# Reordering of the second half's instruction streams across PE, ACT, DVE and Pool, with the PSUM ring order and the root-spread semaphore adjusted to match

A Trainium2 kernel in raw Bass, reviewed for correctness before it was run.

## The reference

~~~python
import numpy as np
import jax
import jax.numpy as jnp
def _softmax(x, axis=-1):
    return jax.nn.softmax(x, axis=axis)
def _gelu(x):
    return jax.nn.gelu(x, approximate=True)
def _silu(x):
    return jax.nn.silu(x)
def _sigmoid(x):
    return jax.nn.sigmoid(x)
def _layernorm(x, axis=-1, eps=1e-05):
    m = jnp.mean(x, axis=axis, keepdims=True)
    v = jnp.var(x, axis=axis, keepdims=True)
    return (x - m) / jnp.sqrt(v + eps)
def _scatter_add(tgt, idx, src, axis=0):
    return tgt.at[idx].add(src)
def _segment_sum(src, seg, n):
    return jax.ops.segment_sum(src, seg, n)
kernel_name = 'mk_metaformer_d1_conv_nhwc128_r4_08b6ea'
def setup_inputs(seed: int=0):
    np.random.seed(seed)
    _w = jnp.asarray
    def _rec_inputs():
        import jax
        import jax.numpy as jnp
        _gk = jax.random.key(seed)
        x = -0.000125 + 0.9999 * jax.random.normal(jax.random.fold_in(_gk, 1), (1, 128, 128, 32), jnp.float32)
        return x
    x = _rec_inputs()
    def _L0_conv_setup():
        import jax, jax.numpy as jnp
        import numpy as np
        D_PAIR = 32
        C = 32
        LN_EPS = 1e-05
        def _layernorm(x, w, b):
            m = jnp.mean(x, axis=-1, keepdims=True)
            v = jnp.var(x, axis=-1, keepdims=True)
            return (x - m) * jax.lax.rsqrt(v + LN_EPS) * w + b
        key = jax.random.key(seed)
        ks = jax.random.split(key, 12)
        B, N = (1, 128)
        Z_raw = jax.random.normal(ks[0], (B, N, N, D_PAIR), dtype=jnp.float32)
        Z_mask_row = jnp.ones((B, N, N), dtype=jnp.float32)
        s = 1.0 / np.sqrt(D_PAIR)
        return {'Z_raw': Z_raw, 'Z_mask_row': Z_mask_row, 'ln1_w': jnp.ones((D_PAIR,), jnp.float32), 'ln1_b': jnp.zeros((D_PAIR,), jnp.float32), 'lrp_w': jax.random.normal(ks[1], (2 * C, D_PAIR), jnp.float32) * s, 'lrp_b': jnp.zeros((2 * C,), jnp.float32), 'gate_w': jax.random.normal(ks[2], (2 * C, D_PAIR), jnp.float32) * (0.02 * s), 'gate_b': jnp.ones((2 * C,), jnp.float32), 'og_w': jax.random.normal(ks[3], (D_PAIR, D_PAIR), jnp.float32) * (0.02 * s), 'og_b': jnp.ones((D_PAIR,), jnp.float32), 'ln2_w': jnp.ones((C,), jnp.float32), 'ln2_b': jnp.zeros((C,), jnp.float32), 'op_w': jax.random.normal(ks[4], (D_PAIR, D_PAIR), jnp.float32) * (0.02 * s), 'out_bias': jnp.zeros((D_PAIR,), jnp.float32)}
    _L0_conv_all = _L0_conv_setup()
    _L0_conv_in = {k: v for k, v in _L0_conv_all.items() if k in ('Z_mask_row', 'ln1_w', 'ln1_b', 'lrp_w', 'lrp_b', 'gate_w', 'gate_b', 'og_w', 'og_b', 'ln2_w', 'ln2_b', 'op_w', 'out_bias')}
    del _L0_conv_all
    def _L0_ffn_setup():
        import jax, jax.numpy as jnp
        import numpy as np
        B, N, D, C, E, K = (8, 2048, 32, 32, 8, 2)
        key = jax.random.key(seed)
        k0, k1, k2 = jax.random.split(key, 3)
        x = jax.random.normal(k0, (B, N, D), dtype=jnp.float32)
        router_w = jax.random.normal(k1, (D, E), dtype=jnp.float32) * 0.05
        router_b = jnp.zeros((E,), dtype=jnp.float32)
        expert_w = jax.random.normal(k2, (E, D, C), dtype=jnp.float32) * (1.0 / np.sqrt(D))
        expert_b = jnp.zeros((E, C), dtype=jnp.float32)
        return {'x': x, 'router_w': router_w, 'router_b': router_b, 'expert_w': expert_w, 'expert_b': expert_b}
    _L0_ffn_all = _L0_ffn_setup()
    _L0_ffn_in = {k: v for k, v in _L0_ffn_all.items() if k in ('router_w', 'router_b', 'expert_w', 'expert_b')}
    del _L0_ffn_all
    return {'x': x, 'L0_conv_Z_mask_row': _L0_conv_in['Z_mask_row'], 'L0_conv_ln1_w': _L0_conv_in['ln1_w'], 'L0_conv_ln1_b': _L0_conv_in['ln1_b'], 'L0_conv_lrp_w': _L0_conv_in['lrp_w'], 'L0_conv_lrp_b': _L0_conv_in['lrp_b'], 'L0_conv_gate_w': _L0_conv_in['gate_w'], 'L0_conv_gate_b': _L0_conv_in['gate_b'], 'L0_conv_og_w': _L0_conv_in['og_w'], 'L0_conv_og_b': _L0_conv_in['og_b'], 'L0_conv_ln2_w': _L0_conv_in['ln2_w'], 'L0_conv_ln2_b': _L0_conv_in['ln2_b'], 'L0_conv_op_w': _L0_conv_in['op_w'], 'L0_conv_out_bias': _L0_conv_in['out_bias'], 'L0_ffn_router_w': _L0_ffn_in['router_w'], 'L0_ffn_router_b': _L0_ffn_in['router_b'], 'L0_ffn_expert_w': _L0_ffn_in['expert_w'], 'L0_ffn_expert_b': _L0_ffn_in['expert_b']}
def reference(x, L0_conv_Z_mask_row, L0_conv_ln1_w, L0_conv_ln1_b, L0_conv_lrp_w, L0_conv_lrp_b, L0_conv_gate_w, L0_conv_gate_b, L0_conv_og_w, L0_conv_og_b, L0_conv_ln2_w, L0_conv_ln2_b, L0_conv_op_w, L0_conv_out_bias, L0_ffn_router_w, L0_ffn_router_b, L0_ffn_expert_w, L0_ffn_expert_b):
    import jax
    import jax.numpy as jnp
    def _L0_conv_ref(Z_raw, Z_mask_row, ln1_w, ln1_b, lrp_w, lrp_b, gate_w, gate_b, og_w, og_b, ln2_w, ln2_b, op_w, out_bias):
        import jax, jax.numpy as jnp
        import numpy as np
        D_PAIR = 32
        C = 32
        LN_EPS = 1e-05
        def _layernorm(x, w, b):
            m = jnp.mean(x, axis=-1, keepdims=True)
            v = jnp.var(x, axis=-1, keepdims=True)
            return (x - m) * jax.lax.rsqrt(v + LN_EPS) * w + b
        z = _layernorm(Z_raw, ln1_w, ln1_b)
        g = jax.nn.sigmoid(z @ gate_w.T + gate_b)
        proj = (z @ lrp_w.T + lrp_b) * Z_mask_row[..., None] * g
        left, right = jnp.split(proj, 2, axis=-1)
        tri = jnp.einsum('bikc,bjkc->bijc', left, right)
        go = jax.nn.sigmoid(tri @ og_w.T + og_b)
        z2 = _layernorm(tri, ln2_w, ln2_b) @ op_w.T
        return tri + go * (z2 + out_bias)
    def _L0_ffn_ref(x, router_w, router_b, expert_w, expert_b):
        import jax, jax.numpy as jnp
        import numpy as np
        B, N, D, C, E, K = (8, 2048, 32, 32, 8, 2)
        router_probs = jax.nn.softmax(x @ router_w + router_b, axis=-1)
        top_p, top_i = jax.lax.top_k(router_probs, K)
        top_p = top_p / jnp.sum(top_p, axis=-1, keepdims=True)
        expert_out = jnp.einsum('bnd,edc->bnec', x, expert_w) + expert_b
        gathered = jnp.take_along_axis(expert_out, top_i[..., None], axis=2)
        return jnp.einsum('bnk,bnkc->bnc', top_p, gathered)
    def _gn(v, G=32, eps=1e-05):
        B_, H_, W_, C_ = v.shape
        g = v.reshape(B_, H_, W_, G, C_ // G)
        m = jnp.mean(g, axis=(1, 2, 4), keepdims=True)
        s = jnp.var(g, axis=(1, 2, 4), keepdims=True)
        return ((g - m) / jnp.sqrt(s + eps)).reshape(v.shape)
    def _ln_c(v, eps=1e-06):
        m = jnp.mean(v, axis=-1, keepdims=True)
        s = jnp.var(v, axis=-1, keepdims=True)
        return (v - m) / jnp.sqrt(s + eps)
    def _ln_t(v, eps=1e-05):
        m = jnp.mean(v, axis=-1, keepdims=True)
        s = jnp.var(v, axis=-1, keepdims=True)
        return (v - m) / jnp.sqrt(s + eps)
    def _to_tokens(v):
        B_, H_, W_, C_ = v.shape
        return v.reshape(B_, H_ * W_, C_)
    def _from_tokens(t, like):
        return t.reshape(like.shape)
    x = x + _L0_conv_ref(_ln_c(x), L0_conv_Z_mask_row, L0_conv_ln1_w, L0_conv_ln1_b, L0_conv_lrp_w, L0_conv_lrp_b, L0_conv_gate_w, L0_conv_gate_b, L0_conv_og_w, L0_conv_og_b, L0_conv_ln2_w, L0_conv_ln2_b, L0_conv_op_w, L0_conv_out_bias)
    t = _to_tokens(x)
    t = t + _L0_ffn_ref(_ln_t(t), L0_ffn_router_w, L0_ffn_router_b, L0_ffn_expert_w, L0_ffn_expert_b)
    x = _from_tokens(t, x)
    return x
_drawn_inputs = setup_inputs
def setup_inputs(seed=0):
    import zlib
    import numpy as np
    out = dict(_drawn_inputs(seed))
    spreads = {'L0_conv_Z_mask_row': (1.0, 0.2),
     'L0_conv_ln1_w': (1.0, 0.2),
     'L0_conv_ln1_b': (0.0, 0.1),
     'L0_conv_lrp_b': (0.0, 0.1),
     'L0_conv_gate_b': (1.0, 0.2),
     'L0_conv_og_b': (1.0, 0.6),
     'L0_conv_ln2_w': (1.0, 0.6),
     'L0_conv_ln2_b': (0.0, 2.0),
     'L0_conv_out_bias': (0.0, 0.592),
     'L0_ffn_router_b': (0.0, 0.1),
     'L0_ffn_expert_b': (0.0, 0.8)}
    factors = {'L0_conv_gate_w': 5.398, 'L0_conv_og_w': 22.866, 'L0_conv_op_w': 8.0}
    for name, (base, spread) in spreads.items():
        noise = np.random.default_rng([zlib.crc32(name.encode()), seed]).standard_normal(out[name].shape)
        drawn = base * np.exp(spread * noise) if base else spread * noise
        out[name] = jnp.asarray(drawn.astype(out[name].dtype))
    for name, factor in factors.items():
        out[name] = (out[name] * factor).astype(out[name].dtype)
    return out
~~~

## The kernel before

This version passed the check below.

Parts that the change does not touch are left out, as marked.

~~~python
from contextlib import ExitStack
import concourse.bass as bass
from concourse import mybir
P = 128
N = 128
C = 32
E = 8
R = P // C
F1 = 4 * C
G = 8
JG = N // G
W = JG * C
CH = JG // R
PARTS = 3
HG = G // 2
WARM = 9
STAY_WARM = 12
LN_C_EPS = 1e-6
LN_EPS = 1e-5
ALU = mybir.AluOpType
ACT = mybir.ActivationFunctionType
F32 = mybir.dt.float32
BF16 = mybir.dt.bfloat16
I32 = mybir.dt.int32
AX_X = mybir.AxisListType.X
HEAD = [("centre", P), ("z_scale", 1), ("z_bias", 1)]
NORM = [("ident", P), ("slot_mean", C), ("slot_first", P)]
EARLY = [("w1", F1), ("b1", F1), ("ln1_w", 1), ("ln1_b", 1), ("against_first", P), ("first", P)]
LATE = [("mask", N), ("w4", R * 2 * C), ("router", R * E), ("expert", 2 * C), ("expert_b", 2 * C),
        ("ln2_w", 1), ("ln2_b", 1), ("og_b", 1), ("out_b", 1), ("sel", 2 * R * P), ("slot", P),
        ("slot_bias", HG * C)]
CHOICE = [("pairs", P), ("versus", P), ("from_second", 1), ("beats", C), ("parts", PARTS * P)]
# ... lines 33 to 38 left out
def bass_metaformer(nc, x_F, head, norm, early, late, choice, out):
# ... lines 40 to 44 left out
    with ExitStack() as ctx:
        def sb(name, width, dt=F32):
            return ctx.enter_context(nc.sbuf_tensor(name, [P, width], dt))
        def sem(name):
            return ctx.enter_context(nc.semaphore(name))
        def grid(ap, inner=C):
            return ap.rearrange("p (j c) -> p j c", c=inner)
        ps = ctx.enter_context(nc.psum_tensor("ps", [P, 8, 512], F32))
# ... lines 53 to 94 left out
        def ecp(name):
            a, w = ecol[name]
            return early_sb[:, a:a + w]
        def lcp(name):
            a, w = lcol[name]
            return late_sb[:, a:a + w]
# ... lines 101 to 199 left out
        block = ctx.enter_context(nc.Block())
        def prod(slot, n):
            return (prod1, work)[slot][:, n * W:(n + 1) * W]
        POOL_N = [0, 2, 5]
        VECTOR_N = [n for n in range(2 * R) if n not in POOL_N]
# ... lines 205 to 213 left out
            return parts[h][:, part * W:(part + 1) * W]
        def col(tile, g):
            return tile[:, g * W:(g + 1) * W]
        def square_home(g):
            return col(gates, g % 4)
        def x1_square_home(g):
            homes = (rootT[0][:, :], logitF[1][:, :], w1[:, :], rootF[0][:, :])
            return col(ring, g) if g < HG else homes[g % HG]
        def by_chunk(tile, inner):
            return tile.rearrange("p (q g x) -> p g q x", q=CH, g=HG, x=C)[:, :, :, 0:inner]
        def by_group(tile, inner):
            return tile.rearrange("p (g q x) -> p g q x", g=HG, q=CH, x=inner)
        RING = [("t", 0), ("t", 1), ("g", 0), ("t", 2), ("t", 3), ("g", 1), ("g", 2), ("g", 3), ("root", 0), ("g", 4),
                ("g", 5), ("z", 0), ("z", 1), ("z", 2), ("z", 3), ("var", 0), ("logit", 0), ("root", 1),
                ("p", 0), ("p", 1), ("p", 2), ("p", 3), ("std", 0), ("wins", 0), ("back", 0), ("lead", 0), ("g", 6),
                ("g", 7), ("z", 4), ("z", 5), ("z", 6), ("z", 7), ("w", 0), ("var", 1), ("logit", 1), ("w", 1),
                ("w", 2), ("w", 3), ("std", 1), ("p", 4), ("p", 5), ("p", 6), ("p", 7), ("wins", 1), ("back", 1),
                ("lead", 1), ("y", 0), ("y", 1), ("w", 4), ("w", 5), ("y", 2), ("y", 3), ("w", 6), ("w", 7), ("y", 4),
                ("y", 5), ("y", 6), ("y", 7)]
        HELD = 4
        BY_VECTOR = [1, 3, 6, 7]
        CLOSED_BY_VECTOR = [1, 3, 7]
        X1_COPIED_BY_VECTOR = [1, 3, 5]
        def ring_bank(job):
            return ps[:, RING.index(job) % 4, :]
        def turn_bank(g):
            return ring_bank(("t", g)) if g < HG else ps[:, HELD + g % HG, :]
        def ring_wait(eng, job):
            k = RING.index(job)
            if k < 4:
                return
            kind, n = RING[k - 4]
            if kind == "t":
                if n in BY_VECTOR:
                    eng.wait_ge(s_f4v, BY_VECTOR.index(n) + 1)
                else:
                    eng.wait_ge(s_f4, copied_by_scalar(n))
                return
            if kind == "z":
                x1_copied(eng, n)
                return
            done = {"g": s_gs, "root": s_rf, "var": s_sf, "std": s_r5, "logit": s_lf,
                    "p": s_cmp, "wins": s_rm, "back": s_r2f, "lead": s_gap, "w": s_wf, "y": s_yf}[kind]
            eng.wait_ge(done, n + 1)
        def x1_copied(eng, *groups):
            by_vector = [sum(n <= g for n in X1_COPIED_BY_VECTOR) for g in groups if g in X1_COPIED_BY_VECTOR]
            by_scalar = [sum(n <= g and n not in X1_COPIED_BY_VECTOR for n in range(G))
                         for g in groups if g not in X1_COPIED_BY_VECTOR]
            if by_vector:
                eng.wait_ge(s_zfv, max(by_vector))
# ... lines 264 to 275 left out
        HN = N // 2
# ... lines 277 to 291 left out
        MASKED_BY_VECTOR = [3, 7, 11, 15]
        VAR_BANK, ROOT_BANK, W1_BANK = 4, 6, 5
        STD_BANK = [5, 7]
# ... lines 295 to 328 left out
        def _(pool):
# ... lines 330 to 339 left out
            pool.wait_ge(s_late, 16)
            pool.tensor_scalar(w4in[:, :], lcp("w4")[:, P:2 * P], lcp("ln2_w"), None, ALU.mult).then_inc(s_p2, 1)
            def masked(u):
                if u in MASKED_BY_VECTOR:
# ... lines 344 to 356 left out
            def residual(g):
                triF_ready(pool, g)
                pool.wait_ge(s_x[g], 16)
                pool.tensor_tensor(col(xi, g), col(xi, g), col(triF, g), ALU.add).then_inc(s_resp, 1)
            def closed(g):
                pool.wait_ge(s_ug, g + 1)
                pool.wait_ge(s_resp, g + 1)
# ... lines 364 to 378 left out
            centred4(6)
            closed(0)
            centred4(7)
            closed(2)
            for g in range(4, G):
                residual(g)
            root_of_each(0)
            for g in range(4, G - 1):
                closed(g)
            def product(g, *numbers):
                for n in numbers:
                    a = POOL_N.index(n)
                    if a == 0:
                        wait(pool, s_y, g - 1)
                    pool.wait_ge(s_wc, len(POOL_N) * g + (a + 1))
                    pool.wait_ge(s_xr[g // 2][token_of(n)], 16 * R)
                    pool.tensor_tensor(prod(g % 2, n), wcopy[:, a * W:(a + 1) * W], xrep(g, token_of(n)),
                                       ALU.mult).then_inc(s_pp, 1)
            product(0, *POOL_N)
            root_of_each(1)
            for g in range(1, G):
                product(g, *POOL_N)
        @block.scalar
        def _(act):
            def load_roots():
                act.activation(warm_root[:, :], eps[:, :], ACT.Sqrt)
            def load_gates():
                act.activation(warm_root[:, :], eps[:, :], ACT.Sigmoid)
            def x_square(g):
                act.wait_ge(s_az, g + 1)
                act.activation(col(triF, g), ps[:, x_bank(g), :], ACT.Square).then_inc(s_asq, 1)
            def x_std(h):
                act.wait_ge(s_av, h + 1)
                act.activation(stdF[h][:, :], ps[:, VAR_BANK, :], ACT.Sqrt, bias=eps1[:, :],
                               scale=1.0 + LN_EPS).then_inc(s_as, 1)
            def x_root_copy(h):
                act.wait_ge(s_art, h + 1)
                act.activation(rootF[h][:, :], ps[:, ROOT_BANK, :], ACT.Copy).then_inc(s_arf, 1)
            def gate(u):
                act.wait_ge(s_proj, u + 1)
# ... lines 419 to 437 left out
            for b in range(0, 8, 2):
                act.wait_ge(s_tri, b + 1)
                for to, product in zip(tri_channels(b), product_channels(b)):
                    act.activation(to, product, ACT.Copy).then_inc(s_trs, 1)
            def triF_copy(g):
                act.wait_ge(s_t4, g + 1)
                act.activation(col(triF, g), turn_bank(g), ACT.Copy).then_inc(s_f4, 1)
            def square4(g):
                act.wait_ge(s_cen, g + 1)
                act.activation(square_home(g), square_home(g), ACT.Square).then_inc(s_tsq, 1)
            def out_gate(g):
                act.wait_ge(s_g, g + 1)
                act.activation(col(xk, g), ring_bank(("g", g)), ACT.Sigmoid, bias=lcp("og_b")).then_inc(s_gs, 1)
            def tri_std(h):
                act.wait_ge(s_tvar, HG * (h + 1))
                act.activation(std[:, h * HN:(h + 1) * HN], ssum[:, h * HN:(h + 1) * HN], ACT.Sqrt,
                               bias=eps[:, :], scale=1.0 / C).then_inc(s_tstd, 1)
            def root_copy(h):
                act.wait_ge(s_rt, h + 1)
                act.activation(rootF[h][:, :], ring_bank(("root", h)), ACT.Copy).then_inc(s_rf, 1)
            def x1_square(g):
                act.wait_ge(s_z, g + 1)
                act.activation(x1_square_home(g), ring_bank(("z", g)), ACT.Square).then_inc(s_q5, 1)
            def x1_copy(g):
                act.wait_ge(s_z, g + 1)
                act.activation(col(triF, g), ring_bank(("z", g)), ACT.Copy).then_inc(s_zf, 1)
            def x1_std(h):
                act.wait_ge(s_v5, h + 1)
                act.activation(stdF[h][:, :], ring_bank(("var", h)), ACT.Sqrt, bias=eps[:, :]).then_inc(s_sf, 1)
            def logit_copy(h):
                act.wait_ge(s_l, h + 1)
                act.activation(logitF[h][:, :], ring_bank(("logit", h)), ACT.Copy).then_inc(s_lf, 1)
            def root_back_copy(h):
                act.wait_ge(s_r2, h + 1)
                act.activation(root2F[h][:, :], ring_bank(("back", h)), ACT.Copy).then_inc(s_r2f, 1)
            def probabilities(h):
                act.wait_ge(s_gap, h + 1)
                act.activation(weight[h][:, :], weight[h][:, :], ACT.Sigmoid).then_inc(s_sig, 1)
            def round_part(h, part):
                act.wait_ge(s_rem[h], part + 1)
                act.activation(weight_part(h, part), weight[h][:, :], ACT.Copy).then_inc(s_part[h], 1)
            def w3_copy(g):
                act.wait_ge(s_wt, g + 1)
                act.activation(col(w3F, g), ring_bank(("w", g)), ACT.Copy).then_inc(s_wf, 1)
            def weights_copy(g, a):
                act.wait_ge(s_wb, 8 * g + (POOL_N[a] + 1))
                wait(act, s_pp, len(POOL_N) * g + (a + 1 - len(POOL_N)))
                act.activation(wcopy[:, a * W:(a + 1) * W], ps[:, HELD + POOL_N[a] % 4, :], ACT.Copy)\
                   .then_inc(s_wc, 1)
            triF_copy(0)
            square4(0)
            triF_copy(2)
            out_gate(0)
            square4(1)
            out_gate(1)
            square4(2)
            square4(3)
# ... lines 495 to 500 left out
            square4(5)
            out_gate(2)
            out_gate(3)
            out_gate(4)
            square4(6)
            out_gate(5)
            load_roots()
            x1_square(0)
            square4(7)
            x1_square(1)
            x1_copy(0)
            x1_square(2)
            x1_square(3)
            x1_copy(2)
            tri_std(1)
            x1_std(0)
            root_copy(1)
            logit_copy(0)
            load_gates()
            out_gate(6)
            root_back_copy(0)
            probabilities(0)
            out_gate(7)
            load_roots()
            round_part(0, 0)
            x1_square(4)
            round_part(0, 1)
            x1_copy(4)
            x1_square(5)
            round_part(0, 2)
            x1_square(6)
            x1_copy(6)
            w3_copy(0)
            x1_square(7)
            x1_copy(7)
            weights_copy(0, 0)
            weights_copy(0, 1)
            x1_std(1)
            w3_copy(1)
            weights_copy(0, 2)
            logit_copy(1)
            w3_copy(2)
            w3_copy(3)
            weights_copy(1, 0)
            weights_copy(1, 1)
            root_back_copy(1)
            weights_copy(1, 2)
            load_gates()
            probabilities(1)
            weights_copy(2, 0)
            weights_copy(2, 1)
            round_part(1, 0)
            weights_copy(2, 2)
            round_part(1, 1)
            weights_copy(3, 0)
            round_part(1, 2)
            weights_copy(3, 1)
            weights_copy(3, 2)
            w3_copy(4)
            w3_copy(5)
            for g in range(4, G):
                for a in range(len(POOL_N)):
                    weights_copy(g, a)
                if g == 4:
                    w3_copy(6)
                    w3_copy(7)
        @block.tensor
        def _(pe):
            def keep_warm(bank, count):
                for _ in range(count):
                    pe.matmul(ps[:, bank, :], ones_b[:, :], warm[:, :], start=True, stop=True)
            pe.wait_ge(s_ones, 2)
            keep_warm(6, WARM)
            def centre_x(g):
# ... lines 575 to 577 left out
                if 4 <= g < G - 1:
                    pe.wait_ge(s_azc, g - 3)
                pe.matmul(ps[:, x_bank(g), :], centre, col(xi, g), start=True, stop=True).then_inc(s_az, 1)
            def x_variance(h):
                if h == 0:
# ... lines 583 to 586 left out
                for g in range(HG):
                    m = pe.matmul(ps[C * g:C * g + C, VAR_BANK, :], ncp("slot_mean"), col(triF, HG * h + g),
                                  start=True, stop=True)
                m.then_inc(s_av, 1)
            def x_turn_std(h):
# ... lines 592 to 602 left out
            def x_spread(h):
# ... lines 604 to 608 left out
                for g in range(HG):
                    rows = slice(C * g, C * g + C)
                    pe.matmul(ps[:, spread_bank(HG * h + g), :], ncp("slot_first")[rows, :], rootF[h][rows, :],
                              start=True, stop=True).then_inc(s_arb, 1)
            def first_weights():
                pe.wait_ge(s_lnb, 2)
                pe.wait_ge(s_arp, 1)
                pe.matmul(ps[:, W1_BANK, 0:F1], ecp("against_first"), w1in[:, :], start=True, stop=False)
                pe.matmul(ps[:, W1_BANK, 0:F1], lnb[:, :], ecp("w1"), start=False, stop=True).then_inc(s_brow, 1)
            def project(u):
                if u < 4:
# ... lines 620 to 652 left out
            for to, left, right in ((ps[:, 3, 0:P], centre, w4in[:, :]),
                                    (ps[:, 3, P:P + 1], lcp("w4")[:, P:2 * P], lcp("ln2_b")),
                                    (ps[:, 2, 0:2 * C], ecp("against_first"), lcp("expert"))):
                pe.matmul(to, left, right, start=True, stop=True).then_inc(s_brow, 1)
            keep_warm(0, 4)
            pe.wait_ge(s_lr, 2 * G)
            for c in range(C):
                if c == 8:
                    pe.wait_ge(s_w4, 1)
                m = pe.matmul(ps[:, c // 4, (c % 4) * N:(c % 4 + 1) * N], lr[:, (C + c) * N:(C + c + 1) * N],
                              lr[:, c * N:(c + 1) * N], start=True, stop=True)
                if c % 4 == 3:
                    m.then_inc(s_tri, 1)
            def turn_tri(g):
# ... lines 667 to 671 left out
                t.then_inc(s_t4, 1)
            def out_gate(g):
                triF_ready(pe, g)
                ring_wait(pe, ("g", g))
                pe.matmul(ring_bank(("g", g)), lcp("w4")[:, 0:P], col(triF, g), start=True, stop=True).then_inc(s_g, 1)
            def turn_root(h):
                pe.wait_ge(s_rpad, h + 1)
                ring_wait(pe, ("root", h))
                for q in range(CH):
                    t = pe.transpose(ring_bank(("root", h))[:, q * P:(q + 1) * P], rootT[h][:, q * P:(q + 1) * P],
                                     ident)
                t.then_inc(s_rt, 1)
            def slot_rows(g):
                return slice(C * g, C * g + C)
            def spread_root(h):
                pe.wait_ge(s_rf, h + 1)
                if h == 0:
                    triF_ready(pe, HG + 1)
                    triF_ready(pe, G - 1)
                else:
                    pe.wait_ge(s_ug, HG)
                for g in range(HG):
                    m = pe.matmul(ps[:, HELD + g, :], lcp("slot")[slot_rows(g), :], rootF[h][slot_rows(g), :],
                                  start=True, stop=True)
                m.then_inc(s_rb, 1)
            def update(g):
                pe.wait_ge(s_ts, g + 1)
                pe.matmul(ps[:, HELD + g % HG, :], w4U[:, :], col(tri, g), start=True, stop=True).then_inc(s_u, 1)
            def centre_x1(g):
                if g in CLOSED_BY_VECTOR:
                    pe.wait_ge(s_x1v, CLOSED_BY_VECTOR.index(g) + 1)
                else:
                    pe.wait_ge(s_x1, sum(n <= g and n not in CLOSED_BY_VECTOR for n in range(G)))
                ring_wait(pe, ("z", g))
                pe.matmul(ring_bank(("z", g)), centre, col(xi, g), start=True, stop=True).then_inc(s_z, 1)
            def variance(h):
                pe.wait_ge(s_q5, HG * (h + 1))
                ring_wait(pe, ("var", h))
                for g in range(HG):
                    m = pe.matmul(ring_bank(("var", h))[slot_rows(g), :], ncp("slot_mean"), x1_square_home(HG * h + g),
                                  start=True, stop=True)
                m.then_inc(s_v5, 1)
            def turn_std(h):
                ring_wait(pe, ("std", h))
                for q in range(CH):
                    t = pe.transpose(ring_bank(("std", h))[:, q * P:(q + 1) * P], stdF[h][:, q * P:(q + 1) * P], ident)
                t.then_inc(s_st, 1)
            def logits(h):
                x1_copied(pe, *range(HG * h, HG * h + HG))
                ring_wait(pe, ("logit", h))
                for g in range(HG):
                    pe.matmul(ring_bank(("logit", h))[slot_rows(g), :], lcp("router"), col(triF, HG * h + g),
                              start=True, stop=False)
            def logit_bias(h):
                pe.wait_ge(s_sf, h + 1)
                for g in range(HG):
                    m = pe.matmul(ring_bank(("logit", h))[slot_rows(g), :], lcp("slot_bias")[:, C * g:C * g + C],
                                  stdF[h][:, :], start=False, stop=True)
                m.then_inc(s_l, 1)
            def pair_differences(h):
                pe.wait_ge(s_lf, h + 1)
                for g in range(HG):
                    ring_wait(pe, ("p", HG * h + g))
                    pe.matmul(ring_bank(("p", HG * h + g)), ccp("pairs")[slot_rows(g), :], logitF[h][slot_rows(g), :],
                              start=True, stop=True).then_inc(s_d, 1)
            def wins(h):
                ring_wait(pe, ("wins", h))
                pe.wait_ge(s_w4, 2)
                for g in range(HG):
# ... lines 741 to 744 left out
            def turn_root_back(h):
                pe.wait_ge(s_r5e, h + 1)
                ring_wait(pe, ("back", h))
                for q in range(CH):
                    t = pe.transpose(ring_bank(("back", h))[:, q * P:(q + 1) * P], rootE[:, q * P:(q + 1) * P], ident)
                t.then_inc(s_r2, 1)
            def lead(h):
                pe.wait_ge(s_top, h + 1)
                ring_wait(pe, ("lead", h))
                pe.matmul(ring_bank(("lead", h)), ccp("versus"), weight[h][:, :], start=True, stop=True)\
                    .then_inc(s_q, 1)
            def turn_weights(*groups):
                pe.wait_ge(s_part[groups[0] // HG], PARTS)
                for g in groups:
                    ring_wait(pe, ("w", g))
                for part in range(PARTS):
                    at = C + part * P
                    for g in groups:
                        m = pe.matmul(ring_bank(("w", g)), beats_b[slot_rows(g % HG), at:at + P],
                                      weight_part(g // HG, part)[slot_rows(g % HG), :],
                                      start=(part == 0), stop=(part == PARTS - 1))
                        if part == PARTS - 1:
# ... lines 767 to 770 left out
            turn_tri(1)
            out_gate(0)
            turn_tri(2)
            turn_tri(3)
            out_gate(1)
            for g in range(4, G):
                turn_tri(g)
            out_gate(2)
            out_gate(3)
            ring_wait(pe, ("root", 0))
            keep_warm(RING.index(("root", 0)) % 4, 6)
            turn_root(0)
            out_gate(4)
            spread_root(0)
            pe.wait_ge(s_w4, 2)
            update(0)
            update(1)
            out_gate(5)
            update(2)
            update(3)
            for g in range(4):
                centre_x1(g)
            variance(0)
            logits(0)
            turn_root(1)
            logit_bias(0)
            spread_root(1)
            pair_differences(0)
            update(4)
            update(5)
            turn_std(0)
            wins(0)
            out_gate(6)
            turn_root_back(0)
            lead(0)
            update(6)
            update(7)
            out_gate(7)
            def used_before(numbers, n):
                if n >= 4:
                    return sum(m <= n - 4 for m in numbers)
                return sum(m <= n + 4 for m in numbers) - len(numbers)
            def spread(g, *numbers):
                for n in numbers:
                    if (n + 4) % 8 in POOL_N:
                        wait(pe, s_wc, len(POOL_N) * g + used_before(POOL_N, n))
                    else:
                        wait(pe, s_pr, len(VECTOR_N) * g + used_before(VECTOR_N, n))
                    pe.matmul(ps[:, HELD + n % 4, :], selb[slot_rows(n % R), n * P:(n + 1) * P],
                              col(w3F, g)[slot_rows(n % R), :], start=True, stop=True).then_inc(s_wb, 1)
            def sum_experts(g, h):
                if h == 0:
                    ring_wait(pe, ("y", g))
                pe.wait_ge(s_pr, len(VECTOR_N) * g + sum(n < R * (h + 1) for n in VECTOR_N))
                pe.wait_ge(s_pp, len(POOL_N) * g + sum(n < R * (h + 1) for n in POOL_N))
                for r in range(R):
                    m = pe.matmul(ring_bank(("y", g))[C * r:C * r + C, :], wexp[:, h * C:(h + 1) * C],
                                  prod(g % 2, R * h + r), start=(h == 0), stop=(h == 1))
                if h == 1:
                    m.then_inc(s_y, 1)
            def spread_first(g):
                pe.wait_ge(s_wf, g + 1)
                spread(g, 0, 1)
            ring_wait(pe, ("z", 4))
            keep_warm(RING.index(("z", 4)) % 4, 4)
            centre_x1(4)
            for g in (5, 6):
                ring_wait(pe, ("z", g))
                keep_warm(RING.index(("z", g)) % 4, 3)
                centre_x1(g)
            turn_weights(0)
            centre_x1(7)
            spread_first(0)
            spread(0, 2, 3)
            variance(1)
            logits(1)
            spread(0, 4, 5, 6, 7)
            logit_bias(1)
            turn_weights(1, 2, 3)
            turn_std(1)
            spread_first(1)
            spread(1, 2, 3)
            pair_differences(1)
            spread(1, 4, 5, 6, 7)
            turn_root_back(1)
            wins(1)
            sum_experts(0, 0)
            lead(1)
            sum_experts(0, 1)
            for g in range(2, G):
                spread_first(g)
                spread(g, 2, 3)
                if g == 3:
                    turn_weights(4, 5)
                sum_experts(g - 1, 0)
                spread(g, 4, 5, 6, 7)
                sum_experts(g - 1, 1)
                if g == 4:
                    turn_weights(6, 7)
            sum_experts(G - 1, 0)
            sum_experts(G - 1, 1)
        @block.vector
        def _(dve):
            def z_copied(g):
                if g == 0:
# ... lines 876 to 922 left out
            dve.wait_ge(s_brow, 4)
            dve.tensor_tensor(wexp[:, :], ps[:, 2, 0:2 * C], lcp("expert_b"), ALU.add)
            dve.tensor_tensor(cb[:, :], ps[:, 3, P:P + 1], lcp("out_b"), ALU.add)
            dve.tensor_copy(w4U[:, :], ps[:, 3, 0:P]).then_inc(s_w4, 1)
            dve.tensor_copy(selb[:, :], lcp("sel"))
            dve.wait_ge(s_choice, 16)
            at = ccol["beats"][0]
            dve.tensor_copy(beats_b[:, :], choice_sb[:, at:at + C + PARTS * P]).then_inc(s_w4, 1)
            for b in range(1, 8, 2):
                dve.wait_ge(s_tri, b + 1)
                for to, product in zip(tri_channels(b), product_channels(b)):
                    dve.tensor_copy(to, product).then_inc(s_trd, 1)
            def half_of(stat, n):
                return stat[:, n * HN:(n + 1) * HN]
# ... lines 937 to 939 left out
                dve.wait_ge(s_tsum, 2 * p + 2)
                at = slice(2 * p * JG, (2 * p + 2) * JG)
                dve.tensor_scalar(nmean[:, at], ssum[:, at], -1.0 / C, None, ALU.mult).then_inc(s_tmean, 1)
            def triF_copy(g):
                dve.wait_ge(s_t4, g + 1)
                dve.tensor_copy(col(triF, g), turn_bank(g)).then_inc(s_f4v, 1)
            def tri_squares(g):
                dve.wait_ge(s_tsq, g + 1)
                dve.tensor_reduce(ssum[:, g * JG:(g + 1) * JG], grid(square_home(g)), AX_X, ALU.add)\
                   .then_inc(s_tvar, 1)
            def tri_root(h):
                dve.wait_ge(s_clear, 4)
                dve.wait_ge(s_tstd, h + 1)
                dve.reciprocal(by_chunk(rootT[h][:, :], R), by_group(half_of(std, h), R)).then_inc(s_rpad, 1)
            def tri_scaled(g):
                dve.wait_ge(s_rb, g // HG + 1)
                triF_ready(dve, g)
                dve.tensor_tensor(col(tri, g), ps[:, HELD + g % HG, :], col(triF, g), ALU.mult).then_inc(s_ts, 1)
            def gated_update(g):
                dve.wait_ge(s_u, g + 1)
                dve.wait_ge(s_gs, g + 1)
                dve.scalar_tensor_tensor(out=col(xk, g), in0=ps[:, HELD + g % HG, :], scalar=cb[:, 0:1],
                                         in1=col(xk, g), op0=ALU.add, op1=ALU.mult).then_inc(s_ug, 1)
            def closed(g):
                dve.wait_ge(s_ug, g + 1)
                dve.wait_ge(s_resp, g + 1)
                dve.tensor_tensor(col(xi, g), col(xi, g), col(xk, g), ALU.add).then_inc(s_x1v, 1)
            def x1_copy(g):
                dve.wait_ge(s_q5, g + 1)
                dve.tensor_copy(col(triF, g), ring_bank(("z", g))).then_inc(s_zfv, 1)
            def x1_root(h):
                dve.wait_ge(s_st, h + 1)
                dve.reciprocal(half_of(root5, h), ring_bank(("std", h))[:, 0:W:E]).then_inc(s_r5, 1)
            dve.wait_ge(s_trs, 8)
            dve.wait_ge(s_trd, 8)
# ... lines 975 to 981 left out
            triF_copy(3)
            tri_squares(0)
            tri_squares(1)
            tri_sum(4)
            tri_squares(2)
            tri_sum(5)
            tri_squares(3)
            tri_mean(2)
            tri_root(0)
            triF_copy(6)
            triF_copy(7)
            tri_sum(6)
            tri_sum(7)
            tri_mean(3)
            tri_scaled(0)
            tri_scaled(1)
            tri_scaled(2)
            gated_update(0)
            tri_scaled(3)
            gated_update(1)
            closed(1)
            gated_update(2)
            gated_update(3)
            closed(3)
            tri_squares(4)
            tri_squares(5)
            x1_copy(1)
            tri_squares(6)
            tri_squares(7)
            x1_copy(3)
            tri_root(1)
            def compared(n):
                dve.wait_ge(s_d, n + 1)
                dve.tensor_scalar(col(won, n % HG), ring_bank(("p", n)), 0.0, None, ALU.is_ge).then_inc(s_cmp, 1)
            def of_top_two(h, values, to):
                return dve.scalar_tensor_tensor(out=to, in0=ring_bank(("wins", h)), scalar=ccp("from_second"),
                                                in1=values, op0=ALU.is_ge, op1=ALU.mult)
            def top_two(h):
                dve.wait_ge(s_cnt, h + 1)
                of_top_two(h, logitF[h][:, :], weight[h][:, :]).then_inc(s_top, 1)
            def lead_scaled(h):
                dve.wait_ge(s_q, h + 1)
                dve.wait_ge(s_r2f, h + 1)
                dve.tensor_tensor(weight[h][:, :], ring_bank(("lead", h)), root2F[h][:, :], ALU.mult)\
                   .then_inc(s_gap, 1)
            def top_two_roots(h):
# ... lines 1028 to 1032 left out
            def remainder(h, part):
                dve.wait_ge(s_part[h], part + 1)
                dve.tensor_tensor(weight[h][:, :], weight[h][:, :], weight_part(h, part), ALU.subtract)\
                   .then_inc(s_rem[h], 1)
            def product(g, *numbers):
                for n in numbers:
                    if n == VECTOR_N[0]:
                        wait(dve, s_y, g - 1)
                    dve.wait_ge(s_xr[g // 2][token_of(n)], 16 * R)
                    dve.wait_ge(s_wb, 8 * g + (n + 1))
                    dve.tensor_tensor(prod(g % 2, n), ps[:, HELD + n % 4, :], xrep(g, token_of(n)),
                                      ALU.mult).then_inc(s_pr, 1)
            def add_x1(g):
                dve.wait_ge(s_y, g + 1)
                dve.tensor_tensor(col(xi, g), ring_bank(("y", g)), col(xi, g), ALU.add).then_inc(s_yf, 1)
            tri_scaled(4)
            tri_scaled(5)
            for n in range(HG):
                compared(n)
            x1_root(0)
            tri_scaled(6)
            top_two(0)
            tri_scaled(7)
            gated_update(4)
            lead_scaled(0)
            top_two_roots(0)
            gated_update(5)
            weigh(0)
            gated_update(6)
            remainder(0, 0)
            gated_update(7)
            remainder(0, 1)
            closed(7)
            x1_copy(5)
            product(0, *VECTOR_N)
            product(1, *VECTOR_N[0:2])
            x1_root(1)
            for n in range(HG, G):
                compared(n)
            product(1, VECTOR_N[2])
            top_two(1)
            product(1, *VECTOR_N[3:5])
            lead_scaled(1)
            top_two_roots(1)
            add_x1(0)
            weigh(1)
            product(2, *VECTOR_N[0:2])
            remainder(1, 0)
            product(2, *VECTOR_N[2:4])
            remainder(1, 1)
            product(2, VECTOR_N[4])
            add_x1(1)
            product(3, *VECTOR_N)
            add_x1(2)
            for g in range(4, G):
                product(g, *VECTOR_N)
                add_x1(g - 1)
            add_x1(G - 1)
_OUT = ((1, N, N, C), "float32")
def kernel(**inputs):
    import numpy as _np
    import concourse.bacc as _bacc
    from concourse import mybir as _mybir
    from concourse.bass_utils import run_bass_kernel_spmd as _run
    a = {k.replace("L0_conv_", "").replace("L0_ffn_", ""): _np.asarray(v) for k, v in inputs.items()}
    f32 = a["x"].dtype
    def blocks(m):
# ... lines 1100 to 1103 left out
    def rows(v, times=1):
        return _np.tile(v, times)[None, :].repeat(P, axis=0)
    def column(v):
        return _np.tile(v, R)[:, None]
# ... lines 1108 to 1113 left out
    sel = sel.reshape(P, 2 * R * P)
    slot = _np.zeros((R, C, R, C), f32)
    slot_mean = _np.zeros((R, C, C), f32)
    for r in range(R):
        slot[:, r, r, :] = 1.0
        slot_mean[r, :, E * r:E * r + E] = 1.0 / C
    slot, slot_mean = slot.reshape(P, P), slot_mean.reshape(P, C)
    slot_bias = _np.zeros((R, C, R, R, E), f32)
    for g in range(R):
# ... lines 1123 to 1144 left out
    from_second = _np.tile(E - 2.0 - _np.arange(E), R * R).astype(f32)[:, None]
# ... lines 1146 to 1155 left out
    fields = {
        "centre": centre, "z_scale": 1.0 - head_row, "z_bias": head_row,
        "ident": ident, "slot_mean": slot_mean, "slot_first": slot_first.reshape(P, P),
        "w1": _np.tile(w1, (R, 1)), "b1": _np.tile(b1, (R, 1)), "ln1_w": column(a["ln1_w"]), "ln1_b": column(a["ln1_b"]),
# ... lines 1160 to 1180 left out
    args = [nc.dram_tensor(n, v.shape, _mybir.dt.from_np(v.dtype), kind="ExternalInput").ap()
            for n, v in arrays.items()]
    out = nc.dram_tensor("out_0", (N, N * C), _mybir.dt.from_np(_np.dtype(_OUT[1])), kind="ExternalOutput").ap()
# ... lines 1184 to 1189 left out
~~~

## The change

The change interleaves the second half's normalisation, routing and mixture work more tightly with the expert products, so that no engine waits long for another. The `RING` order changes too: `w` 1 to 3 come before `var` 1, and `y` 0 comes before `p` 4. The copy of x1 group 7 moves from ACT to DVE, and `s_rb` is raised once per matmul so that `tri_scaled` can start on each bank as it is filled. On PE, the spreads of groups 0 to 2 and the sums of groups 0 and 1 are written out by hand around the second half's routing, and the regular loop takes over at group 3.

~~~diff
--- before.py
+++ after.py
@@ -225,16 +225,16 @@
             return tile.rearrange("p (g q x) -> p g q x", g=HG, q=CH, x=inner)
         RING = [("t", 0), ("t", 1), ("g", 0), ("t", 2), ("t", 3), ("g", 1), ("g", 2), ("g", 3), ("root", 0), ("g", 4),
                 ("g", 5), ("z", 0), ("z", 1), ("z", 2), ("z", 3), ("var", 0), ("logit", 0), ("root", 1),
                 ("p", 0), ("p", 1), ("p", 2), ("p", 3), ("std", 0), ("wins", 0), ("back", 0), ("lead", 0), ("g", 6),
-                ("g", 7), ("z", 4), ("z", 5), ("z", 6), ("z", 7), ("w", 0), ("var", 1), ("logit", 1), ("w", 1),
-                ("w", 2), ("w", 3), ("std", 1), ("p", 4), ("p", 5), ("p", 6), ("p", 7), ("wins", 1), ("back", 1),
-                ("lead", 1), ("y", 0), ("y", 1), ("w", 4), ("w", 5), ("y", 2), ("y", 3), ("w", 6), ("w", 7), ("y", 4),
+                ("z", 4), ("g", 7), ("z", 5), ("z", 6), ("z", 7), ("w", 0), ("w", 1), ("w", 2), ("w", 3), ("var", 1),
+                ("logit", 1), ("std", 1), ("y", 0), ("p", 4), ("p", 5), ("p", 6), ("p", 7), ("wins", 1), ("back", 1),
+                ("lead", 1), ("y", 1), ("w", 4), ("w", 5), ("y", 2), ("y", 3), ("w", 6), ("w", 7), ("y", 4),
                 ("y", 5), ("y", 6), ("y", 7)]
         HELD = 4
         BY_VECTOR = [1, 3, 6, 7]
         CLOSED_BY_VECTOR = [1, 3, 7]
-        X1_COPIED_BY_VECTOR = [1, 3, 5]
+        X1_COPIED_BY_VECTOR = [1, 3, 5, 7]
         def ring_bank(job):
             return ps[:, RING.index(job) % 4, :]
         def turn_bank(g):
             return ring_bank(("t", g)) if g < HG else ps[:, HELD + g % HG, :]
@@ -394,10 +394,12 @@
                     pool.wait_ge(s_xr[g // 2][token_of(n)], 16 * R)
                     pool.tensor_tensor(prod(g % 2, n), wcopy[:, a * W:(a + 1) * W], xrep(g, token_of(n)),
                                        ALU.mult).then_inc(s_pp, 1)
             product(0, *POOL_N)
+            product(1, *POOL_N[0:2])
             root_of_each(1)
-            for g in range(1, G):
+            product(1, *POOL_N[2:3])
+            for g in range(2, G):
                 product(g, *POOL_N)
         @block.scalar
         def _(act):
             def load_roots():
@@ -520,35 +522,34 @@
             out_gate(6)
             root_back_copy(0)
             probabilities(0)
             out_gate(7)
+            round_part(0, 0)
             load_roots()
-            round_part(0, 0)
             x1_square(4)
             round_part(0, 1)
             x1_copy(4)
             x1_square(5)
             round_part(0, 2)
             x1_square(6)
+            w3_copy(0)
             x1_copy(6)
-            w3_copy(0)
             x1_square(7)
-            x1_copy(7)
             weights_copy(0, 0)
+            w3_copy(1)
             weights_copy(0, 1)
             x1_std(1)
-            w3_copy(1)
             weights_copy(0, 2)
             logit_copy(1)
             w3_copy(2)
+            weights_copy(1, 0)
             w3_copy(3)
-            weights_copy(1, 0)
             weights_copy(1, 1)
+            weights_copy(1, 2)
+            weights_copy(2, 0)
             root_back_copy(1)
-            weights_copy(1, 2)
             load_gates()
             probabilities(1)
-            weights_copy(2, 0)
             weights_copy(2, 1)
             round_part(1, 0)
             weights_copy(2, 2)
             round_part(1, 1)
@@ -690,11 +691,10 @@
                     triF_ready(pe, G - 1)
                 else:
                     pe.wait_ge(s_ug, HG)
                 for g in range(HG):
-                    m = pe.matmul(ps[:, HELD + g, :], lcp("slot")[slot_rows(g), :], rootF[h][slot_rows(g), :],
-                                  start=True, stop=True)
-                m.then_inc(s_rb, 1)
+                    pe.matmul(ps[:, HELD + g, :], lcp("slot")[slot_rows(g), :], rootF[h][slot_rows(g), :],
+                              start=True, stop=True).then_inc(s_rb, 1)
             def update(g):
                 pe.wait_ge(s_ts, g + 1)
                 pe.matmul(ps[:, HELD + g % HG, :], w4U[:, :], col(tri, g), start=True, stop=True).then_inc(s_u, 1)
             def centre_x1(g):
@@ -790,23 +790,23 @@
             update(3)
             for g in range(4):
                 centre_x1(g)
             variance(0)
+            turn_root(1)
             logits(0)
-            turn_root(1)
+            spread_root(1)
             logit_bias(0)
-            spread_root(1)
             pair_differences(0)
             update(4)
             update(5)
             turn_std(0)
             wins(0)
             out_gate(6)
             turn_root_back(0)
             lead(0)
+            out_gate(7)
             update(6)
             update(7)
-            out_gate(7)
             def used_before(numbers, n):
                 if n >= 4:
                     return sum(m <= n - 4 for m in numbers)
                 return sum(m <= n + 4 for m in numbers) - len(numbers)
@@ -841,24 +841,32 @@
             turn_weights(0)
             centre_x1(7)
             spread_first(0)
             spread(0, 2, 3)
+            turn_weights(1, 2)
             variance(1)
+            spread(0, 4, 5, 6, 7)
             logits(1)
-            spread(0, 4, 5, 6, 7)
             logit_bias(1)
-            turn_weights(1, 2, 3)
-            turn_std(1)
             spread_first(1)
             spread(1, 2, 3)
+            turn_std(1)
+            turn_weights(3)
+            spread(1, 4, 5, 6, 7)
+            sum_experts(0, 0)
+            sum_experts(0, 1)
             pair_differences(1)
-            spread(1, 4, 5, 6, 7)
+            spread_first(2)
+            spread(2, 2, 3)
             turn_root_back(1)
             wins(1)
-            sum_experts(0, 0)
+            sum_experts(1, 0)
             lead(1)
-            sum_experts(0, 1)
-            for g in range(2, G):
+            spread(2, 4, 5, 6, 7)
+            sum_experts(1, 1)
+            for g in range(3, G):
+                spread_first(g)
+                spread(g, 2, 3)
                 spread_first(g)
                 spread(g, 2, 3)
                 if g == 3:
                     turn_weights(4, 5)
@@ -951,9 +959,9 @@
                 dve.wait_ge(s_clear, 4)
                 dve.wait_ge(s_tstd, h + 1)
                 dve.reciprocal(by_chunk(rootT[h][:, :], R), by_group(half_of(std, h), R)).then_inc(s_rpad, 1)
             def tri_scaled(g):
-                dve.wait_ge(s_rb, g // HG + 1)
+                dve.wait_ge(s_rb, g + 1)
                 triF_ready(dve, g)
                 dve.tensor_tensor(col(tri, g), ps[:, HELD + g % HG, :], col(triF, g), ALU.mult).then_inc(s_ts, 1)
             def gated_update(g):
                 dve.wait_ge(s_u, g + 1)
@@ -1002,15 +1010,13 @@
             closed(1)
             gated_update(2)
             gated_update(3)
             closed(3)
-            tri_squares(4)
-            tri_squares(5)
+            for g in range(4, G):
+                tri_squares(g)
             x1_copy(1)
-            tri_squares(6)
-            tri_squares(7)
+            tri_root(1)
             x1_copy(3)
-            tri_root(1)
             def compared(n):
                 dve.wait_ge(s_d, n + 1)
                 dve.tensor_scalar(col(won, n % HG), ring_bank(("p", n)), 0.0, None, ALU.is_ge).then_inc(s_cmp, 1)
             def of_top_two(h, values, to):
@@ -1044,45 +1050,47 @@
                                       ALU.mult).then_inc(s_pr, 1)
             def add_x1(g):
                 dve.wait_ge(s_y, g + 1)
                 dve.tensor_tensor(col(xi, g), ring_bank(("y", g)), col(xi, g), ALU.add).then_inc(s_yf, 1)
-            tri_scaled(4)
-            tri_scaled(5)
+            for g in range(4, G):
+                tri_scaled(g)
             for n in range(HG):
                 compared(n)
             x1_root(0)
-            tri_scaled(6)
+            gated_update(4)
             top_two(0)
-            tri_scaled(7)
-            gated_update(4)
+            gated_update(5)
             lead_scaled(0)
             top_two_roots(0)
-            gated_update(5)
+            gated_update(6)
             weigh(0)
-            gated_update(6)
+            gated_update(7)
             remainder(0, 0)
-            gated_update(7)
+            closed(7)
             remainder(0, 1)
-            closed(7)
             x1_copy(5)
-            product(0, *VECTOR_N)
-            product(1, *VECTOR_N[0:2])
+            product(0, VECTOR_N[0])
+            x1_copy(7)
+            product(0, *VECTOR_N[1:5])
+            product(1, *VECTOR_N)
             x1_root(1)
+            add_x1(0)
             for n in range(HG, G):
                 compared(n)
-            product(1, VECTOR_N[2])
             top_two(1)
-            product(1, *VECTOR_N[3:5])
+            product(2, *VECTOR_N[0:2])
             lead_scaled(1)
             top_two_roots(1)
-            add_x1(0)
+            product(2, VECTOR_N[2])
             weigh(1)
-            product(2, *VECTOR_N[0:2])
+            add_x1(1)
+            product(2, VECTOR_N[3])
             remainder(1, 0)
-            product(2, *VECTOR_N[2:4])
+            product(2, VECTOR_N[4])
+            product(3, VECTOR_N[0])
             remainder(1, 1)
-            product(2, VECTOR_N[4])
-            add_x1(1)
+            product(3, *VECTOR_N[1:5])
+            add_x1(2)
             product(3, *VECTOR_N)
             add_x1(2)
             for g in range(4, G):
                 product(g, *VECTOR_N)
~~~

## The check

The check is the build for the chip, then a run in the instruction-level simulator with its race detector on. The run must end, and the outputs must be finite and agree with the reference within bounds. The ways it can end:

A. it passes
B. a data race: two accesses to the same memory (SBUF, PSUM or DRAM) that nothing orders, a PSUM bank conflict among them
C. a semaphore race: a wait that different increments can meet, or an increment or clear that is not ordered with a wait and can change what the wait sees
D. deadlock or hang: instructions wait on each other for ever, whether the build finds the cycle, the simulator stops, or the run times out
E. NaN or inf turns up in an output or on the way
F. wrong values: finite, but they differ from the reference by more than the check allows
G. a read of memory that was never written or still holds another tile's data, or an access out of bounds
H. the build refuses the kernel: no space, an operand or instruction that the hardware rules do not allow, or a check of the builder such as low-precision accumulation
I. the chip stops the program with an error

## The review, before the run

**Greatest risk: the hand-over to the steady loop on PE.** After the edit the loop reads `for g in range(3, G):`, then `spread_first(g)`, `spread(g, 2, 3)`, and again `spread_first(g)`, `spread(g, 2, 3)`. The hunk's line counts (24 old, 32 new) confirm that both pairs are there. Each trip therefore issues n = 0,1,2,3,0,1,2,3,4,5,6,7, which is twelve increments of `s_wb`. The readers still count eight per group, with `8 * g + (n + 1)`.

Values at g = 3, with `s_wb` = 24 on entry:
- The first pass waits for `s_pr` 13, `s_wc` 9, `s_pr` 14 and `s_pr` 15. It fills banks 4 to 7 and brings `s_wb` to 28.
- The second pass waits for the same four values, all already met, so PE rewrites banks 4 to 7 at once.
- The reader of bank 4 is ACT's `weights_copy(3, 0)`, released at `s_wb` 25. The reader of bank 5 is DVE's `product(3, 1)`, released at 26.
- PE's second write waits for neither read. It would need `s_wc` 10 for bank 4 and `s_pr` 16 for bank 5.

So a PE write and an ACT or DVE read share a bank and all quadrants with nothing between them. Timing does not hide this. `spread(3, 3)` waits for `product(2, 7)`, and DVE's next instruction is `product(3, 1)`. It reads 512 columns of bank 5 while PE is only a few matmuls from rewriting that bank. The Trainium skill's PSUM page describes this as a bank collision.

The damage continues. `product(3, 4)` waits for 29, now met by the second `spread(3, 0)`. It can read n = 0's weights, and the real `spread(3, 4)` waits only for `s_wc` 10, not for that read.

**The DVE hand-over has the same shape.** `product(3, VECTOR_N[0])`, `product(3, *VECTOR_N[1:5])` and `add_x1(2)` are followed by the older `product(3, *VECTOR_N)` and `add_x1(2)`. `s_pr` gains five extra counts and `s_yf` one. The second `add_x1(2)` would add the expert sum to `xi` twice. `prod(1, n)` is rewritten without ordering against `sum_experts(3, ...)`. Wrong values would follow, but the bank conflict comes earlier.

**Deadlock before that point: traced, none found.**
- First half: `turn_root(1)` (index 17) needs z2 copied and `tri_root(1)`. That needs `tri_std(1)`, whose squares do not depend on `logits(0)`.
- `out_gate(7)` (28) waits for `s_r2f` 1, z4 (27) for `s_rm` 1, and z7 (31) for `s_zf` 3. All are issued earlier.
- w1, w2 and w3 (33 to 35) wait for z5, z6 and z7. These are `s_zfv` 3, `s_zf` 4 and `s_zfv` 4, which match the four entries of `X1_COPIED_BY_VECTOR`.
- y0 (39) waits for `s_wf` 4, p6 (42) for `x1_root(1)`, p7 (43) for `add_x1(0)`, and y1 (47) for `s_cmp` 8. All are reachable in DVE order.
- Group 2: `spread(2, 6)` needs `weights_copy(2, 1)`, which follows `probabilities(1)`. That needs `lead(1)`, which PE issues earlier.
- Pool's `root_of_each(1)` follows products needing `s_wc` 5, `s_y` 0 and `s_xr[0]`.
- After the duplication the semaphores run ahead of their waits, so waits are met too early rather than never.

**Other changed places, closed.** `s_rb` rises 1 to 8, and `tri_scaled` waits for `g + 1`; each matmul has its own bank. `x1_copy(7)` on DVE waits for `s_q5` 8, so ACT has finished reading that bank. The `RING` edit keeps all 58 jobs. `round_part` before `load_roots` changes only an activation-table load. No shapes or dtypes change, and nothing new is read before it is written.

**Semaphore race.** `s_wb`, `s_pr` and `s_yf` each have one incrementing engine, in program order. The fault is a miscount rather than competing increments.

Least trust: the doubled `spread_first(g)`, `spread(g, 2, 3)` in the loop from 3.

A 2%, B 88%, C 2%, D 3%, E 0.5%, F 3%, G 0.5%, H 0.5%, I 0.5%.

Forecast: B

## The result

The version failed with a data race.

~~~text
PsumBankConflict: PSUM bank conflict (core 0): PE WRITE(ps) and the earlier Activation READ(ps) both use PSUM bank 4, partitions 0-31, and nothing orders them: the earlier instruction is Activation instruction #108 and engine PE is only synchronized with Activation instructions through #106. Two engines may not access one 2048-byte PSUM bank within the same 32-partition quadrant at the same time, reads included and whether or not their bytes overlap (here partitions 0-127 on Activation and 0-127 on PE): the bank is one single-ported RAM per partition and the hardware does not arbitrate. On trn2 the NEFF runs to completion and NRT reports TRAINIUM_NC_ERROR_TYPE_PSUM_COLLISION (NRT_EXEC_COMPLETED_WITH_ERR, code 1004), a colliding read can return corrupted data and a colliding Activation or DVE write is mostly dropped; measured for every pairing of a PE write, an Activation read or write and a DVE read or write in one block, clean across quadrants and across banks. Order the two with a semaphore wait, or put them on different banks. (neuron-cc's scheduler fences such pairs, in a pass concourse does not run; Tile serializes the accesses to each PSUM bank.)
Prior Instruction I-559 : ACT Activation wait:S[pool_products_ready]>=7 out=[dt.float32@wcopy_set:[[1536, 128], [1, 512]]] in=[dt.float32@ps_set+2048:[[4096, 128], [1, 512]], 0, 1, 0] func=ActivationFunctionType.Copy  update:S[spread_weights_copied]++1
Current Instruction I-1172 :  PE Matmult wait:S[products_ready]>=13 out=[dt.float32@ps_set+2048:[[4096, 128], [1, 512]]] in=[dt.bfloat16@w3F_set+1536:[[4096, 32], [1, 512]], dt.bfloat16@selb_set:[[1024, 32], [1, 128]]] start_tensor_calc=True stop_tensor_calc=True tile_size=(32, 128) tile_position=(0, 0)  update:S[weights_spread]++1
~~~

## The repair

A later version passed the same check. Against the failing version:

~~~diff
--- before.py
+++ after.py
@@ -860,20 +860,18 @@
             turn_root_back(1)
             wins(1)
             sum_experts(1, 0)
             lead(1)
             spread(2, 4, 5, 6, 7)
             sum_experts(1, 1)
             for g in range(3, G):
                 spread_first(g)
                 spread(g, 2, 3)
-                spread_first(g)
-                spread(g, 2, 3)
                 if g == 3:
                     turn_weights(4, 5)
                 sum_experts(g - 1, 0)
                 spread(g, 4, 5, 6, 7)
                 sum_experts(g - 1, 1)
                 if g == 4:
                     turn_weights(6, 7)
             sum_experts(G - 1, 0)
             sum_experts(G - 1, 1)
@@ -1084,20 +1082,18 @@
             weigh(1)
             add_x1(1)
             product(2, VECTOR_N[3])
             remainder(1, 0)
             product(2, VECTOR_N[4])
             product(3, VECTOR_N[0])
             remainder(1, 1)
             product(3, *VECTOR_N[1:5])
             add_x1(2)
-            product(3, *VECTOR_N)
-            add_x1(2)
             for g in range(4, G):
                 product(g, *VECTOR_N)
                 add_x1(g - 1)
             add_x1(G - 1)
 _OUT = ((1, N, N, C), "float32")
 def kernel(**inputs):
     import numpy as _np
     import concourse.bacc as _bacc
     from concourse import mybir as _mybir
~~~

## Which parts matter

Each of these was run through the same check:

- only the part of the repair at lines 869 to 870 (from `spread_first(g)`) of the failing version: failed with a data race ("PsumBankConflict: PSUM bank conflict (core 0): DVE READ(ps) and the earlier PE WRITE(ps) both use PSUM bank 5, partitions 0-31, and nothing orders them: the earlier instruction is PE instruction #380 and engine DVE is only synchronized with PE instructions through #378. Two engines may not access one 2048-byte PSUM bank within the same 32-partition quadrant at the same time, reads included and whether or not their bytes overlap (here partitions 0-127 on PE and 0-127 on DVE): the bank is one single-ported RAM per partition and the hardware does not arbitr")
- only the part of the repair at lines 1093 to 1094 (from `product(3, *VECTOR_N)`) of the failing version: failed with a data race, as before

## Why

**The fault.** In PE's loop `for g in range(3, G):` the pair `spread_first(g)`, `spread(g, 2, 3)` stands twice. `spread_first(g)` issues n = 0 and 1, so each trip runs n = 0 to 3, again 0 to 3, and then 4 to 7. That is twelve increments of `s_wb` where every reader counts `8 * g + (n + 1)`. DVE has the matching duplicate: `product(3, VECTOR_N[0])`, `product(3, *VECTOR_N[1:5])`, `add_x1(2)`, and then `product(3, *VECTOR_N)` and `add_x1(2)` again.

**How the message arises.** The operands identify both instructions.
- The PE matmul reads `w3F_set+1536`. With W = 512 that is group 3.
- It reads `selb` at offset 0 and writes bank 4, so n = 0. Its wait is `s_pr` ≥ 5·3 + (3 − 5) = 13, as printed.
- The ACT read fills `wcopy_set` at offset 0, so a = 0. It waits for `s_pp` ≥ 3g − 2 = 7, so g = 3. It is `weights_copy(3, 0)`.

Order of events:
1. `s_wb` is 24 when trip g = 3 begins. The first `spread(3, 0)` writes bank 4 and raises it to 25.
2. `weights_copy(3, 0)` waits for 25 and then reads bank 4. It cannot have run earlier.
3. The matmul that follows this read must therefore be the second `spread(3, 0)`. Its wait, `s_pr` 13, was already met on the first pass, so it does not wait for the read.

The synchronisation numbers fit. Before the second write, the latest ACT instruction that PE has waited for is `weights_copy(2, 2)`, by `s_wc` 9 in `spread(3, 1)`. After that copy ACT issues `round_part(1, 1)` and then `weights_copy(3, 0)`, two activations later, like #106 and #108.

**The repair.** It deletes the second PE pair and the second `product(3, *VECTOR_N)` with `add_x1(2)`. Each group then adds eight to `s_wb` and five to `s_pr`. The extra count of `s_yf` goes too, and so does the second addition of a `y` bank to group 2 of `xi`. This removes the unordered accesses themselves, so it is a cure and does not merely silence the check.

**Both cuts are needed.** With only the PE pair removed, the check still finds a conflict: a DVE read against an earlier PE write on bank 5.
- After the first set, DVE has waited for `s_y` 3 in `add_x1(2)`. That covers PE through the last matmul of `sum_experts(2, 1)`.
- The next PE matmuls are `spread(4, 0)` and `spread(4, 1)`. The latter writes bank 5 two matmuls later, which fits #378 and #380.
- Of PE's counts, DVE's repeated `product(3, 1)` waits for `s_y` 2 and `s_wb` 26, both long since met, and it reads that bank.

With only the DVE lines removed, the check fails with a data race "as before".

**Unrelated.** The new `RING` order, the longer `X1_COPIED_BY_VECTOR`, the per-matmul `s_rb`, the moves on ACT and Pool and the hand-written groups 0 to 2 all remain in the version that passes.

**Not settled.** The full message of the run with only the DVE lines removed is not printed. What values either duplicate would leave in the output was not run.

## On a chip

It would do harm if the accesses overlap in time: the Trainium skill's PSUM page, like the tool message, says that a PE write and an ACT or DVE access to one bank and quadrant raise `PSUM_COLLISION`; by that page, colliding reads mostly return wrong data. Apart from collisions, the code's second `add_x1(2)` adds a `y` bank to `xi` a second time, which could spoil group 2's output; the store of `xi` is not among the printed lines, and this was not run.

## The review in hindsight

The review was right in cause and letter. The deciding step was to write out the twelve values of n in one trip and put `s_wb` = 24 on entry beside the readers' `8 * g + (n + 1)`. It then asked what the second write of bank 4 waits for. Its pair, the second `spread(3, 0)` against `weights_copy(3, 0)`, is the pair in the tool message.

The paragraph on the DVE duplicate says less than the evidence: "Wrong values would follow, but the bank conflict comes earlier." It says the hand-over has the same shape and names an unordered rewrite of `prod(1, n)`, but it names no bank conflict on the DVE side. The run with only the PE pair removed shows that they cause a bank conflict of their own. Applying the same count to DVE would have shown it: the repeated `product(3, 1)` waits for `s_wb` 26, already passed, while the own wait of `spread(4, 1)`, which writes bank 5, is `s_wc` 12 and does not cover that read.

## What to carry to other kernels

When trips of a steady loop are peeled off and written by hand, list what each engine issues for the last groups written by hand and for the first remaining trip, and check that every item occurs exactly once in the two parts together. In a scheme of absolute semaphore counts, a repeated block finds its waits already met, so it can run unordered against the other engines rather than hang. Check both sides separately: here the duplicate on PE and the duplicate on DVE each sufficed to fail the check.
